# A change to a kernel

A Trainium2 kernel in raw Bass. Each change is traced through the code before it is run; then its result is given, and at the end why.

## The inputs

From the reference program:

~~~python
kernel_name = 'mk_macaron_d1_jaxref_r8_b0f5b7'
~~~

The reference program's inputs, by name, type and shape:

~~~text
L0_attn_x: float32 [16, 256, 128]
L0_attn_W_attn: float32 [128, 384]
L0_attn_b_attn: float32 [384]
L0_attn_W_proj: float32 [128, 128]
L0_attn_b_proj: float32 [128]
L0_ffn_Wg: float32 [16, 128]
L0_ffn_bg: float32 [16]
L0_ffn_Wgu: float32 [16, 128, 256]
L0_ffn_bgu: float32 [16, 256]
L0_ffn_Wd: float32 [16, 128, 128]
L0_ffn_bd: float32 [16, 128]
~~~

## The kernel

This version passes the check below. Parts that the changes do not touch are left out, as marked.

~~~python
from contextlib import ExitStack
import numpy as np
import concourse.bass as bass
from concourse import mybir
F32 = mybir.dt.float32
F32R = mybir.dt.float32r
BF16 = mybir.dt.bfloat16
I32 = mybir.dt.int32
U32 = mybir.dt.uint32
ALU = mybir.AluOpType
ACT = mybir.ActivationFunctionType
AX = mybir.AxisListType
P = 128
B, T, C = 16, 256, 128
N = B * T
NT = N // P
QUAD = 4
# ... lines 18 to 20 left out
E, TOPK, F = 16, 2, 128
ROW = C + 1
REGION = N + P
TILES = N * TOPK // P + E
UNROLL = 8
DUOS = UNROLL // 2
TURNS = TILES // UNROLL
ALPHA, LIMIT, EPS = 1.702, 7.0, 1e-5
ROUND = 1.5 * 2.0 ** 23
EW = 2 * F + C
# ... lines 31 to 33 left out
GRP = 4
QT = T // P
HALF = P // 2
PARTS = HALF // D
ROWS_V = HALF + D
SLOTS = 4
UNITS = SLOTS * GRP
TURNS_A = B // SLOTS
K_ID, K_TRI = 0, 128
# ... lines 43 to 50 left out
def shape_constants():
# ... lines 52 to 56 left out
    k[:, K_EW:K_EW + E] = np.arange(E) * EW
# ... lines 58 to 72 left out
class Chain:
    def __init__(self, eng, sem):
        self.eng, self.sem, self.count, self.turns = eng, sem, 0, 0
    def mark(self, ins):
        ins.then_inc(self.sem, 1)
        self.count += 1
        return self.count + self.turns
    def wait(self, value=None):
        self.eng.wait_ge(self.sem, self.count + self.turns if value is None else value)
    def begin(self, turn, per_turn):
        self.start, self.per_turn = self.count, per_turn
        self.turns = turn * per_turn
    def end(self, turns):
        assert self.count - self.start == self.per_turn, (self.count - self.start, self.per_turn)
        self.count = self.start + turns * self.per_turn
        self.turns = 0
def build_block(nc, x, w_g, b_g, w_gu, w_d, b_gu, b_d, b_attn, b_proj, w_attn, w_proj, konst, out):
    ctx = ExitStack()
    with ctx:
        def sb(name, shape, dt=F32):
            return ctx.enter_context(nc.sbuf_tensor(name, shape, dt))
        def sem(name):
            return ctx.enter_context(nc.semaphore(name))
        banks = ctx.enter_context(nc.psum_tensor("banks", [P, 8, 512], F32))
        bank = [banks[:, i, :] for i in range(8)]
        rows_dram = nc.dram_tensor("rows_by_expert", (P + E * REGION, ROW), F32, kind="Internal").ap()
        stack_dram = [[nc.dram_tensor(f"{n}_by_part{i}", (P, PARTS, QUAD * P), BF16, kind="Internal").ap() for i in range(2)] for n in "qk"]
        results_dram = nc.dram_tensor("results_by_token", ((N * TOPK + TILES * P), C), F32, kind="Internal").ap()
        xs = sb("x_resident", [P, QT + NT, C])
        xr = xs[:, QT:, :]
        kc = sb("konst_sb", [P, K_W])
        ident = kc[:, K_ID:K_ID + P]
        tri = sb("tri", [P, P], BF16)
        ones = sb("ones", [P, P], BF16)
        utri = sb("utri", [E, 2 * E], BF16)
        wg = sb("wg", [P, E])
        bg = sb("bg", [P, E])
        w_all = sb("w_experts", [P, E * EW])
        zeros = sb("zeros", [P, ROW])
        NB = E + 1
        bias_in = sb("bias_in", [NB, EW])
# ... lines 114 to 120 stand in the diff
        mv = sb("mv", [P, NT, 2])
        veps = sb("veps", [P, NT])
        rstd = sb("rstd", [P, NT])
        neghalf = sb("neghalf", [P, NT])
        xnT = sb("xnT", [P, 2, QUAD * P])
# ... lines 126 to 149 left out
        tabc = sb("tabc", [P, 2], I32)
        zrow = sb("zrow", [E, 1], I32)
        tab = sb("tab", [1, 2 * TILES + E], I32)
        xt = sb("xt", [P, UNROLL, ROW])
        goes_to = sb("goes_to", [P, UNROLL], I32)
# ... lines 155 to 161 stand in the diff
        w_out = sb("w_proj_sb", [P, C])
        bqk = sb("bqk", [P, 2])
        identb = sb("identb", [P, P], BF16)
        mask_q = sb("mask_q", [P, P], BF16)
        mask_k = sb("mask_k", [P, P], BF16)
# ... lines 167 to 173 left out
        parts = [sb(f"{n}_parts", [P, 3, QUAD * P], BF16) for n in "qk"]
        rest = [buf.rearrange("p a n f -> p (a n f)") for buf in (sig, upc)]
        stack = [sb(f"{n}_stack", [P, SLOTS // 2, H // 2, QUAD * P], BF16) for n in "qk"]
        mraw = sb("mraw", [P, QT, GRP])
        mrest = sb("mrest", [P, QT, GRP])
# ... lines 179 to 191 stand in the diff
            return f == 1 and q < MERGED
        def rows_of(f, q):
            return row_bufs[q % BUFS] if merged(f, q) else rows[:, QUAD * q:QUAD * q + QUAD, :, :]
        def xnT_of(f, q):
            return xT.rearrange("p a c -> p (a c)") if merged(f, q) else xnT[:, q % 2, :]
# ... lines 197 to 203 left out
        def read_until(s):
            return sum(2 * q + first <= s for q in range(MERGED) for first in (3, 5))
        last_results = vz.rearrange("p a w -> p (a w)")[:, 0:NT * TOPK * C].rearrange("p (n c) -> p n c", n=NT)
# ... lines 207 to 210 left out
        s_setup = sem("s_setup")
# ... lines 212 to 228 left out
        s_tab = sem("s_tab")
# ... lines 230 to 232 left out
        s_wts = sem("s_wts")
        s_xt = [sem(f"s_xt{i}") for i in range(UNROLL)]
        s_xTp = sem("s_xTp")
        s_goes = sem("s_goes")
        s_xT = sem("s_xT")
# ... lines 238 to 245 stand in the diff
        s_got = [sem(f"s_got{i}") for i in range(NQ)]
        s_comb = sem("s_comb")
        s_out = sem("s_out")
        s_watt = sem("s_watt")
        s_asetup = sem("s_asetup")
# ... lines 251 to 285 left out
        PAIRS = TILES // 2
        block = ctx.enter_context(nc.Block())
        def stack_all(sp):
            def stack_pair(turn, half):
                x = turn * 2 + half
                first = isinstance(x, int)
                scored = None if first else sp.snap(x * 8 - 8)
                for which in range(2):
                    sp.wait_ge(a_low[which], x + 1)
                    if which == 0 and not first:
                        sp.wait_ge(a_st, scored)
                    src, dst = parts[which], stack_dram[which][half]
                    if which == 0:
# ... lines 299 to 305 left out
                for which in range(2):
                    sp.wait_ge(a_spread[which], x * 48 + 48)
                    sp.dma_start(stack[which][:, half, :, :], stack_dram[which][half].rearrange("(m r) p t -> (r p) m t", m=H // 2)).then_inc(a_stack[half], 16)
            for half in range(2):
                stack_pair(0, half)
            with sp.Fori(1, TURNS_A) as t:
                for half in range(2):
                    stack_pair(t, half)
        def zero_tiles(eng, half):
            with eng.Fori(0, E // 8) as e:
                for r in registers(nc, eng, tab[0:1, bass.ds(e * 4 + (2 * TILES + half * E // 2), 4)], E * REGION):
                    eng.dma_start(rows_dram[bass.ds(r, P), :], zeros[:, :]).then_inc(s_zero, 16)
        @block.sync
        def _(sp):
# ... lines 320 to 325 left out
            sp.dma_start(bias_in[0:E, 0:2 * F], b_gu).then_inc(s_bias3, 16)
            sp.dma_start(bias_in[0:E, 2 * F:EW], b_d).then_inc(s_bias3, 16)
            sp.dma_start(bias_in[E:NB, 0:C], b_attn[2:3, :]).then_inc(s_bias3, 16)
            sp.dma_start(bias_in[E:NB, C:2 * C], b_proj).then_inc(s_bias3, 16)
            sp.dma_start(bias_in[E:NB, 2 * C:EW], b_proj).then_inc(s_bias3, 16)
# ... lines 331 to 337 stand in the diff
            sp.dma_start(w_out[:, :], w_proj).then_inc(s_watt, 16)
            for i in range(2):
                sp.dma_start(bqk[:, i:i + 1], b_attn[i:i + 1, :].rearrange("a c -> c a")).then_inc(s_watt, 16)
            for f in range(2):
                if f == 1:
                    stack_all(sp)
                sp.wait_ge(s_ends, f + 1)
                sp.dma_start(tab[0:1, 2 * TILES:2 * TILES + E], zrow[:, :]).then_inc(s_tab_ends, 16)
# ... lines 346 to 352 left out
                for k in range(2):
                    sp.dma_start(tab[0:1, k * TILES:(k + 1) * TILES], tabc[0:TILES, k:k + 1]).then_inc(s_tab, 16)
                sp.wait_ge(s_tab, 32 * (f + 1))
# ... lines 356 to 360 left out
                def rows_of_tiles(turn, u):
                    return registers(nc, sp, tab[0:1, bass.ds(turn * UNROLL + (TILES + u), 4)], E * REGION)
                def load_tile(r, u):
                    sp.dma_start(xt[:, u, :], rows_dram[bass.ds(r, P), :]).then_inc(s_xt[u], 16)
                for u in range(0, UNROLL, 4):
                    for i, r in enumerate(rows_of_tiles(0, u)):
                        load_tile(r, u + i)
                with sp.Fori(1, TURNS) as t:
                    for k in range(DUOS):
                        sp.wait_ge(s_goes, t * DUOS + (k + 1 - DUOS) + f * PAIRS)
# ... lines 371 to 374 left out
            for k in range(DUOS):
                sp.wait_ge(s_store[k], 32 * TURNS * 2)
            for q in range(1, NQ, 2):
                sp.dma_start(last_results[:, q * QUAD:(q + 1) * QUAD, :], results_t[:, q * QUAD:(q + 1) * QUAD, :]).then_inc(s_got[q], 16)
            for q in range(NQ):
                sp.wait_ge(s_comb, q + 1)
                sp.dma_start(out_t[:, QUAD * q:QUAD * q + QUAD, :], xr[:, QUAD * q:QUAD * q + QUAD, :]).then_inc(s_out, 16)
            sp.wait_ge(s_out, 16 * NQ)
        @block.gpsimd
# ... lines 384 to 389 stand in the diff
                    def load_results(x):
                        pool.dma_start(a_yg.rearrange("p (n k) c -> p n (k c)", n=QUAD), results_t[:, bass.ds(x * QUAD, QUAD), :]).then_inc(a_got, 16)
                    def root_of_pair(x):
                        pool.wait_ge(a_veps, x)
                        nc.gpsimd.tensor_tensor(a_rs[:, :], a_ve[:, :], neghalf[:, 0:QUAD], ALU.pow).then_inc(a_rstd, 1)
                    def parts_of_pair(x):
                        for which in range(2):
                            pool.wait_ge(s_pool, 2)
                            pool.wait_ge(a_rest[which], x)
                            nc.gpsimd.tensor_copy(parts[which][:, 1, :], rest[which][:, :]).then_inc(a_mid, 1)
                            pool.wait_ge(a_mid, x * 2 + (which - 3))
                            nc.gpsimd.tensor_tensor(parts[which][:, 2, :], rest[which][:, :], parts[which][:, 1, :],
                                                    ALU.subtract).then_inc(a_low[which], 1)
# ... lines 403 to 406 left out
                    with pool.Fori(2, B // 2) as x:
# ... lines 408 to 417 left out
                def scatter(q):
                    pool.wait_ge(s_pos, f * NQ + q + 1)
                    pool.wait_ge(s_copy, f * NQ + q + 1)
                    for i in range(QUAD):
                        for k in range(TOPK):
                            c = (QUAD * q + i) * TOPK + k
                            pool.indirect_dma_start(
                                out=rows_dram, out_offset=bass.IndirectOffsetOnAxis(ap=posi[:, c:c + 1], axis=0),
# ... lines 426 to 445 left out
                with pool.Fori(f * TURNS + 1, (f + 1) * TURNS + 1) as t:
                    for k in range(DUOS):
                        pool.wait_ge(s_pool, 2)
                        pool.wait_ge(s_ysb[k], t)
                        for i in range(2):
                            pool.indirect_dma_start(
                                out=results_dram, out_offset=bass.IndirectOffsetOnAxis(ap=goes_to[:, 2 * k + i:2 * k + i + 1], axis=0),
                                in_=ysb[:, k, i, :], in_offset=None).then_inc(s_store[k], 16)
                for k in range(DUOS):
                    pool.wait_ge(s_store[k], 32 * TURNS * (f + 1))
        def attention_scalar(act, router):
            def evac_xT(x):
                act.wait_ge(a_Tp, x + 1)
                nc.scalar.activation(xaT[:, :], bank[7][:, :], ACT.Identity).then_inc(a_xT, 1)
            def high(which, x):
                act.wait_ge(a_made[which], x + 1)
                beyond_first(act, a_spread[which], x * 48)
                nc.scalar.activation(parts[which][:, 0, :], bank[7][:, :], ACT.Identity, bias=bqk[:, which:which + 1]).then_inc(a_high[which], 1)
            def evac_v(x, half):
                act.wait_ge(a_v, x + 1)
                to = vz[:, half * 2 * QT * GRP:(half + 1) * 2 * QT * GRP, :].rearrange("p a (j w) -> p a j w", j=GRP)
                nc.scalar.activation(to[:, :, :, 0:D], bank[7][:, :].rearrange("p (a j d) -> p a j d", j=GRP, d=D), ACT.Identity).then_inc(a_vs, 1)
            def evac_max(t, s):
                n = t * UNITS + s
                act.wait_ge(a_mTp, n + 1)
                beyond_first(act, a_st, n - 1)
                nc.scalar.activation(mT[:, s % 2, :], bank[7][0:3 * GRP, 0:QT * P], ACT.Identity, scale=-1.0).then_inc(a_mT, 1)
            def exp(t, s):
                n = t * UNITS + s
                act.wait_ge(a_st, n + 1)
                nc.scalar.activation(pT[:, s % 2, :],
                                     banks[:, 3:6, :].rearrange("p a q -> p (a q)"), ACT.Exp, scale=SCALE).then_inc(a_exp, 1)
            def evac_sums(b):
                act.wait_ge(a_pv, (b + 1) * GRP)
                act.wait_ge(a_y, b * 2 + 2)
                nc.scalar.activation(ysum[:, :], bank[6][:, :], ACT.Identity).then_inc(a_ysum, 1)
# ... lines 482 to 508 left out
        def _(act):
            for f in range(2):
                def copy_rows(q):
                    act.wait_ge(s_xn, f * NQ + q + 1)
                    nc.scalar.activation(rows_of(f, q)[:, :, 1, 0:C], rows_of(f, q)[:, :, 0, 0:C], ACT.Identity).then_inc(s_copy, 1)
                def evac_xn(q):
# ... lines 515 to 519 left out
                    nc.scalar.activation(xnT_of(f, q), bank[7] if merged(f, q) else bank[q % 2], ACT.Identity).then_inc(s_xnT, 1)
                def router(t, s):
                    if isinstance(t, int) and t == TURNS_A - 1:
# ... lines 523 to 530 left out
                    evac_xn(q)
                act.wait_ge(s_mask, (f + 1) * NQ)
                nc.scalar.activation(wts[:, 0, :], gap[:, :], ACT.Sigmoid).then_inc(s_wts, 1)
                nc.scalar.activation(wts[:, 1, :], gap[:, :], ACT.Sigmoid, scale=-1.0).then_inc(s_wts, 1)
                act.wait_ge(s_tab_ends, 16 * (f + 1))
                if f == 0:
# ... lines 537 to 562 stand in the diff
                act.dma_start(last_results[:, q * QUAD:(q + 1) * QUAD, :], results_t[:, q * QUAD:(q + 1) * QUAD, :]).then_inc(s_got[q], 16)
        def attention_vector(dve, ch, router):
            def row(x, i):
                return xr[:, bass.ds(x * QUAD + i, 1), :].rearrange("p a c -> p (a c)")
            def combine(x):
                dve.wait_ge(a_got, (x + 1) * 16)
                for k in range(TOPK):
                    for i in range(QUAD):
                        last = nc.vector.scalar_tensor_tensor(out=row(x, i), in0=a_yg[:, TOPK * i + k, :], scalar=wts[:, k, bass.ds(x * QUAD + i, 1)],
                                                              in1=row(x, i), op0=ALU.mult, op1=ALU.add)
                        if k < TOPK - 1:
                            ch.mark(last)
                    if k < TOPK - 1:
                        ch.wait()
                last.then_inc(a_comb, 1)
            def settle():
                ch.wait()
                ch.mark(nc.vector.memset(spare[:, :], 0.0))
            def stats(x):
# ... lines 582 to 588 left out
                ch.wait()
                nc.vector.tensor_scalar(a_ve[:, :], a_mv[:, :, 1], EPS, None, ALU.add).then_inc(a_veps, 1)
            def normalise(x):
                dve.wait_ge(a_rstd, x + 1)
                beyond_first(dve, a_Tp, x)
                for i in range(QUAD):
                    last = nc.vector.tensor_scalar(xa[:, i, :], row(x, i), a_mv[:, i, 0:1], a_rs[:, i:i + 1], ALU.subtract, ALU.mult)
                last.then_inc(a_xn, 1)
            def split_rest(which, x):
                dve.wait_ge(a_high[which], x + 1)
                beyond_first(dve, a_low[which], x)
                nc.vector.scalar_tensor_tensor(out=rest[which][:, :], in0=bank[7][:, :], scalar=bqk[:, which:which + 1],
                                               in1=parts[which][:, 0, :], op0=ALU.add, op1=ALU.subtract).then_inc(a_rest[which], 1)
            def row_max(t, s):
                n = t * UNITS + s
                dve.wait_ge(a_s, n + 1)
                beyond_first(dve, a_mTp, n)
                ch.mark(nc.vector.tensor_reduce(mraw[:, 0, :], bank[0][:, :].rearrange("p (g k) -> p g k", g=GRP), AX.X, ALU.max))
                ch.mark(nc.vector.tensor_reduce(mraw[:, 1, :], banks[:, 1:3, :].rearrange("p a (g k) -> p (a g) k", g=2), AX.X, ALU.max))
                ch.wait()
                ch.mark(nc.vector.tensor_copy(mparts[:, :, 0, :], mraw[:, :, :]))
                ch.wait()
                ch.mark(nc.vector.tensor_tensor(mrest[:, :, :], mraw[:, :, :], mparts[:, :, 0, :], ALU.subtract))
                ch.wait()
                ch.mark(nc.vector.tensor_copy(mparts[:, :, 1, :], mrest[:, :, :]))
                ch.wait()
                nc.vector.tensor_tensor(mparts[:, :, 2, :], mrest[:, :, :], mparts[:, :, 1, :], ALU.subtract).then_inc(a_max, 1)
            def divide(b, half):
# ... lines 617 to 620 left out
                ch.wait()
                for i in range(2):
                    g, r = 2 * half + i, i * HALF
                    last = nc.vector.tensor_tensor(yT[g * 32:(g + 1) * 32, :], ysum[r:r + 32, c], rsum[r + 32:r + 64, c], ALU.mult)
                last.then_inc(a_y, 1)
            def add_attention(b):
                dve.wait_ge(a_proj, b + 2)
                rows = xs[:, bass.ds((b + 1) * QT, QT), :].rearrange("p n c -> p (n c)")
                nc.vector.tensor_tensor(rows, bank[7][:, 0:QT * C], rows, ALU.add).then_inc(a_x2, 1)
            for x in range(2):
# ... lines 631 to 633 left out
                if x == 0:
                    for which in range(2):
                        split_rest(which, 0)
                        dve.wait_ge(a_rest[which], 1)
                        ch.mark(nc.vector.tensor_copy(parts[which][:, 1, :], rest[which][:, :]))
                        ch.wait()
                        nc.vector.tensor_tensor(parts[which][:, 2, :], rest[which][:, :], parts[which][:, 1, :],
                                                ALU.subtract).then_inc(a_low[which], 1)
            row_max(0, 0)
            row_max(0, 1)
            def unit(t, s):
# ... lines 645 to 655 left out
                if steps.add is not None:
                    add_attention(steps.add)
# ... lines 658 to 666 left out
            add_attention(B - 1)
        @block.vector
        def _(dve):
            ch = Chain(dve, s_vec)
            def setup():
# ... lines 672 to 677 stand in the diff
                nc.vector.tensor_copy(mask_q[:, :], kc[:, K_MQ:K_MQ + P]).then_inc(s_asetup, 1)
                nc.vector.tensor_copy(mask_k[:, :], kc[:, K_MK:K_MK + P]).then_inc(s_asetup, 1)
                nc.vector.memset(zeros[:, C:ROW], float(2 * (N * TOPK + TILES * P))).then_inc(s_number, 1)
                nc.vector.memset(ysum[:, :], 1.0).then_inc(a_ysum, 1)
                nc.vector.memset(xs[:, 0:QT, :], 0.0).then_inc(s_asetup, 1)
                nc.vector.tensor_copy(select[:, :, :].rearrange("p a k -> p (a k)"), kc[0:3 * GRP, K_SEL:K_SEL + GRP * P]).then_inc(s_asetup, 1)
            for f in range(2):
                def stats(q):
# ... lines 686 to 691 left out
                    ch.wait()
                    for t in range(QUAD * q, QUAD * q + QUAD):
                        ch.mark(nc.vector.bn_aggr(mv[:, t, :], st6[:, t, :]))
                def variances(q0, q1):
                    ch.wait()
                    ts = slice(QUAD * q0, QUAD * q1)
                    nc.vector.tensor_scalar(veps[:, ts], mv[:, ts, 1], EPS, None, ALU.add).then_inc(s_veps, 1)
                def normalise(q):
                    if merged(f, q) and q >= BUFS:
                        dve.wait_ge(s_buf[q % BUFS], 16 * QUAD * TOPK * (q // BUFS))
                    nc.vector.tensor_copy(rows_of(f, q)[:, :, :, C], kc[:, K_NUM + q * QUAD * TOPK:K_NUM + (q + 1) * QUAD * TOPK].rearrange(
                        "p (n k) -> p n k", k=TOPK)).then_inc(s_number, 1)
                    dve.wait_ge(s_rstd, q // 2 + 3 if f == 1 else 1 if q < EARLY else 2)
                    for t in range(QUAD * q, QUAD * q + QUAD):
                        last = nc.vector.tensor_scalar(rows_of(f, q)[:, t - QUAD * q, 0, 0:C], xr[:, t, :], mv[:, t, 0:1], rstd[:, t:t + 1],
                                                       ALU.subtract, ALU.mult)
                    last.then_inc(s_xn, 1)
# ... lines 709 to 715 left out
                def after_read(q, what):
                    if merged(f, q):
                        dve.wait_ge(s_read, reads[what, q])
                    else:
                        ch.wait()
                def read_logits(q):
                    dve.wait_ge(s_logit, f * NQ + q + 1)
                    read(q, "logits", nc.vector.tensor_tensor(lg[:, q, :, :], logits_bank(f, q).rearrange("p (n e) -> p n e", n=QUAD),
                                                              bg[:, :].unsqueeze(1).to_broadcast([P, QUAD, E]), ALU.add))
                def top2(q):
# ... lines 726 to 729 left out
                    ch.wait()
# ... lines 731 to 733 left out
                    ch.wait()
                    ch.mark(nc.vector.tensor_copy(mif[:, ts, :], mi[:, ts, 0:TOPK]))
                    ch.wait()
# ... lines 737 to 740 left out
                    ch.wait()
                    ch.mark(nc.vector.tensor_tensor(mask[:, ts, :], oh[:, ts, 0, :], oh[:, ts, 1, :], ALU.add))
                    ch.wait()
                    ch.mark(nc.vector.tensor_reduce(msum[:, q, :], mask[:, ts, :].rearrange("p n e -> p e n"), AX.X, ALU.add))
                    ch.wait()
                    nc.vector.tensor_tensor(macc[:, q + 1, :], macc[:, q, :], msum[:, q, :], ALU.add).then_inc(s_mask, 1)
                def read_ranks(q):
                    dve.wait_ge(s_rank, f * NQ + q + 1)
                    read(q, "ranks", nc.vector.tensor_tensor(rank[:, q, :, :], ranks_bank(f, q).rearrange("p (n e) -> p n e", n=QUAD),
                                                             kc[:, K_BASE:K_BASE + E].unsqueeze(1).to_broadcast([P, QUAD, E]), ALU.add))
                def positions(q):
                    after_read(q, "ranks")
                    for k in range(TOPK):
                        ch.mark(nc.vector.tensor_tensor(
                            rsel[:, q, :, :].rearrange("p (n k) e -> p n k e", k=TOPK)[:, :, k, :],
                            oh[:, QUAD * q:QUAD * q + QUAD, k, :], rank[:, q, :, :], ALU.mult))
                    ch.wait()
                    cs = slice(QUAD * TOPK * q, QUAD * TOPK * (q + 1))
                    ch.mark(nc.vector.tensor_reduce(posf[:, cs], rsel[:, q, :, :], AX.X, ALU.add))
                    ch.wait()
                    nc.vector.tensor_copy(posi[:, cs], posf[:, cs]).then_inc(s_pos, 1)
                def split_biases():
                    dve.wait_ge(s_bias3, 80)
                    ch.mark(nc.vector.tensor_copy(bias_hi[:, :], bias_in[:, :]))
                    ch.wait()
                    ch.mark(nc.vector.tensor_tensor(bias_in[:, :], bias_in[:, :], bias_hi[:, :], ALU.subtract))
                    ch.wait()
                    ch.mark(nc.vector.tensor_copy(bias_mid[:, :], bias_in[:, :]))
                    ch.wait()
                    ch.mark(nc.vector.tensor_tensor(bias_in[:, :], bias_in[:, :], bias_mid[:, :], ALU.subtract))
                    ch.wait()
                    nc.vector.tensor_copy(bias_lo[:, :], bias_in[:, :]).then_inc(s_setup, 1)
                def router(t, s, before):
                    if not isinstance(t, int) or t < TURNS_A - 1:
# ... lines 775 to 829 left out
                nc.vector.tensor_scalar(zrow[:, :], bank[6][0:E, 0:1], kc[0:E, K_BASEP:K_BASEP + 1], None, ALU.add).then_inc(s_ends, 1)
                ch.mark(nc.vector.tensor_scalar(cnt[:, :], bank[6][0:E, 0:P], 1.0 / P, (P - 1.0) / P - 0.5 + 0.5 / P, ALU.mult, ALU.add))
                ch.wait()
                ch.mark(nc.vector.tensor_scalar(cntr[:, :], cnt[:, :], ROUND, None, ALU.add))
                ch.wait()
                nc.vector.tensor_scalar(ntile[:, :], cntr[:, :], -ROUND, None, ALU.add).then_inc(s_ntile, 1)
                dve.wait_ge(s_cum, f + 1)
                ch.mark(nc.vector.tensor_copy(cum[:, :], bank[7][:, 0:2 * E]))
                ch.wait()
                ch.mark(nc.vector.scalar_tensor_tensor(out=delta[:, :], in0=cum[:, E:2 * E], scalar=float(P),
                                                       in1=kc[:, K_BASE:K_BASE + E], op0=ALU.mult, op1=ALU.subtract))
                ch.mark(nc.vector.tensor_scalar(below[:, :], cum[:, :], kc[:, K_ROW:K_ROW + 1], None, ALU.is_le))
                ch.wait()
                ch.mark(nc.vector.tensor_tensor(hot[:, :], below[:, E:2 * E], below[:, 0:E], ALU.subtract))
                ch.mark(nc.vector.tensor_scalar(rowof[:, :], delta[:, :], -1.0, kc[:, K_ROW128:K_ROW128 + 1], ALU.mult, ALU.add))
                ch.wait()
                ch.mark(nc.vector.tensor_tensor(tmp2[:, 0, :], hot[:, :], kc[:, K_EW:K_EW + E], ALU.mult))
                ch.mark(nc.vector.tensor_tensor(tmp2[:, 1, :], hot[:, :], rowof[:, :], ALU.mult))
                ch.wait()
# ... lines 849 to 854 stand in the diff
                def gate(t, k):
                    n = t * DUOS + k + f * PAIRS
                    beyond_first(dve, s_store[k], (t + f * TURNS) * 32)
# ... lines 858 to 879 stand in the diff
                    dve.wait_ge(s_got[q], 16)
                    for k in range(TOPK):
                        for t in range(q * QUAD, (q + 1) * QUAD):
                            ins = nc.vector.scalar_tensor_tensor(out=xr[:, t, :], in0=last_results[:, t, k * C:(k + 1) * C],
                                                                 scalar=wts[:, k, t:t + 1], in1=xr[:, t, :], op0=ALU.mult, op1=ALU.add)
                            if k < TOPK - 1:
                                ch.mark(ins)
                        if k < TOPK - 1:
                            ch.wait()
                    ins.then_inc(s_comb, 1)
        def attention_tensor(pe, router):
            pe.wait_ge(s_watt, 64)
            pe.wait_ge(s_asetup, 5)
            def rows_T(x):
                pe.wait_ge(a_xn, x + 1)
                for i in range(QUAD):
                    last = nc.tensor.transpose(bank[7][:, i * P:(i + 1) * P], xa[:, i, :], ident)
                last.then_inc(a_Tp, 1)
            def project(which, x):
                if which == 0:
                    pe.wait_ge(a_xT, x + 1)
                nc.tensor.matmul(bank[7][:, :], w_in[:, which * C:(which + 1) * C], xaT[:, :], start=True, stop=True).then_inc(a_made[which], 1)
# ... lines 902 to 908 stand in the diff
                v, j = s // GRP, s % GRP
                r = j % 2 * HALF
                return slice(r, r + HALF), v // 2, 2 * g + j // 2, v % 2 * T
            def scores(t, s):
                n, v, j = t * UNITS + s, s // GRP, s % GRP
                if j == 0 and v % 2 == 0:
                    pe.wait_ge(a_stack[v // 2], (t + 1) * 32)
                beyond_first(pe, a_max, n)
# ... lines 917 to 926 left out
                for g in range(GRP):
                    r, pair, m, o = head(t, s, g)
                    for kt in range(QT):
                        c = g % 2 * T + kt * P
                        last = nc.tensor.matmul(bank[1 + g // 2][:, c:c + P], q[r, pair, m, o + P:o + T], k[r, pair, m, o + kt * P:o + (kt + 1) * P],
                                                start=False, stop=g % 2 == 1 and kt == 1)
                last.then_inc(a_s, 1)
            def max_T(t, s):
                n = t * UNITS + s
                pe.wait_ge(a_max, n + 1)
                for qt in range(QT):
                    last = nc.tensor.matmul(bank[7][0:3 * GRP, qt * P:(qt + 1) * P], mparts[:, qt, :, :].rearrange("p a g -> p (a g)"),
                                            identb[:, :], start=True, stop=True)
                last.then_inc(a_mTp, 1)
            def weights(t, s):
                n = t * UNITS + s
                pe.wait_ge(a_mT, n + 1)
                beyond_first(pe, a_exp, n)
# ... lines 945 to 957 left out
                for g in range(GRP):
                    r, pair, m, o = head(t, s, g)
                    last = nc.tensor.matmul(bank[5][:, g * P:(g + 1) * P], k[r, pair, m, o + P:o + T], q[r, pair, m, o + P:o + T],
                                            start=False, stop=g == GRP - 1)
                last.then_inc(a_st, 1)
            def weigh_values(t, s):
# ... lines 964 to 969 left out
                for g in range(GRP):
                    r, c = g % 2 * HALF, g // 2 * T
                    for kt in range(QT):
                        of_head = vz[:, (v * QT + kt) * GRP + g, j * HALF:(j + 1) * HALF]
                        w = pT[:, s % 2, g * T:(g + 1) * T] if kt == 0 else pT[:, s % 2, GRP * T + g * P:GRP * T + (g + 1) * P]
                        last = nc.tensor.matmul(bank[6][r:r + HALF, c + kt * P:c + T], of_head, w,
                                                start=j == 0 and g < 2 and kt == 0, stop=j == GRP - 1 and g >= 2 and kt == 1)
                last.then_inc(a_pv, 1)
            def project_out(b):
# ... lines 979 to 985 stand in the diff
            project(0, 0)
            pe.wait_ge(a_rest[0], 1)
            project(1, 0)
            pe.wait_ge(a_rest[1], 1)
            values(0)
# ... lines 991 to 1003 left out
            def last_turn(t):
                return isinstance(t, int) and t == TURNS_A - 1
# ... lines 1006 to 1012 left out
            def unit(t, s):
# ... lines 1014 to 1042 left out
                if last_turn(t) and any(router_step(s, first) is not None for first in (2, 3, 5)):
# ... lines 1044 to 1050 left out
        def _(pe):
            pe.wait_ge(s_const, 48)
            for f in range(2):
                def transposes(q):
# ... lines 1055 to 1058 left out
                    for i in range(QUAD):
                        last = nc.tensor.transpose(to[:, i * P:(i + 1) * P], rows_of(f, q)[:, i, 0, 0:C], ident)
                    last.then_inc(s_xnTp, 1)
                def logits(q):
                    pe.wait_ge(s_xnT, f * NQ + q + 1)
                    if q >= 2:
                        pe.wait_ge(s_mask, f * NQ + q - 1)
                    for i in range(QUAD):
                        last = nc.tensor.matmul(logits_bank(f, q)[:, i * E:(i + 1) * E], xnT_of(f, q)[:, i * P:(i + 1) * P], wg[:, :],
                                                start=True, stop=True)
# ... lines 1069 to 1075 stand in the diff
                    o = ranks_bank(f, q)
                    nc.tensor.matmul(o, tri[:, :], mask[:, QUAD * q:QUAD * q + QUAD, :].rearrange("p n e -> p (n e)"), start=True, stop=False)
                    for i in range(QUAD - 1):
                        n = QUAD - 1 - i
                        nc.tensor.matmul(o[:, (i + 1) * E:].rearrange("p (n e) -> p n e", n=n), ones[:, :],
                                         mask[:, QUAD * q + i, :].unsqueeze(1).to_broadcast([P, n, E]), start=False, stop=False)
                    nc.tensor.matmul(o.rearrange("p (n e) -> p n e", n=QUAD), ones[:, :],
# ... lines 1083 to 1093 left out
                    if q < NQ:
                        transposes(q)
                        logits(q)
                    if q > f * MERGED:
                        ranks(q - 1)
# ... lines 1099 to 1108 stand in the diff
                    if key not in held:
# ... lines 1110 to 1149 stand in the diff
        b = t * SLOTS + v
        last = isinstance(t, int) and t == TURNS_A - 1
        half = v // 2
        self.half = 1 - half
        def pair(ahead):
            x = t * 2 + half + ahead
            return x if not isinstance(x, int) or x < B // 2 else None
        self.scores_next = not last or s + 2 < UNITS
        self.max_next = not last or s + 1 < UNITS
        self.q = self.k = self.v = self.x = self.sums = self.project = None
        self.divide = self.add = self.combine = self.normalise = None
# ... lines 1161 to 1172 left out
        if j == 0 and (not isinstance(b, int) or b > 0):
# ... lines 1174 to 1176 left out
        if j == 3:
            self.project = self.add = b - 1
def after(t, s, ahead):
    return t + (s + ahead) // UNITS, (s + ahead) % UNITS
def attention_loop(eng, unit, chain):
    unit(0, 0)
    with eng.Fori(0, TURNS_A - 1) as t:
        if chain:
            chain[0].begin(t, chain[1])
        for s in range(1, UNITS + 1):
            unit(t, s)
    if chain:
        chain[0].end(TURNS_A - 1)
    for s in range(1, UNITS):
        unit(TURNS_A - 1, s)
ATT_CHAIN = 116
def registers(nc, eng, table, most):
    return nc.values_load_multi_w_load_instructions(table, engines=[eng.engine], min_val=0, max_val=most,
                                                    skip_runtime_bounds_check_because="the table is made on the chip")[1]
# ... lines 1196 to 1203 stand in the diff
            turn, k2 = t + pair // DUOS, pair % DUOS
            if isinstance(turn, int) and not from_turn <= turn < to_turn:
                continue
            step(turn, k2)
    def turn(t):
        for k in range(DUOS):
            slot(t, k, 0, TURNS)
# ... lines 1211 to 1218 stand in the diff
    import concourse.bacc as bacc
    from concourse.bass_utils import run_bass_kernel_spmd
    w = {k: np.asarray(v) for k, v in inputs.items()}
    parts = {
        "x": w["L0_attn_x"].reshape(N, C),
        "w_g": w["L0_ffn_Wg"].T,
        "b_g": w["L0_ffn_bg"],
        "w_gu": w["L0_ffn_Wgu"].reshape(E, C, F, 2).transpose(1, 0, 3, 2).reshape(C, E * 2 * F),
        "w_d": w["L0_ffn_Wd"].transpose(1, 0, 2).reshape(F, E * C),
        "b_gu": w["L0_ffn_bgu"].reshape(E, F, 2).transpose(0, 2, 1).reshape(E, 2 * F),
        "b_d": w["L0_ffn_bd"],
        "b_attn": w["L0_attn_b_attn"].reshape(3, C),
        "b_proj": w["L0_attn_b_proj"].reshape(1, C),
# ... lines 1232 to 1240 left out
    out = nc.dram_tensor("out", (N, C), F32, kind="ExternalOutput").ap()
# ... lines 1242 to 1244 left out
~~~

## The check

Each version is built for the chip and then run in the instruction-level simulator with its race detector on. The run must end, and the outputs must be finite and agree with the reference within bounds. A version can fail by a data race, a semaphore race, a deadlock, NaN or inf, wrong values, a read of memory that it has not written, or a refusal by the build. The simulator fills memory that was never written with NaN and refuses most reads of bytes that still belong to an earlier tile.

## Change 1, to the kernel above

~~~diff
--- before.py
+++ after.py
@@ -114,7 +114,7 @@
         bias_hi = sb("bias_hi", [NB, EW], BF16)
         bias_mid = sb("bias_mid", [NB, EW], BF16)
         bias_lo = sb("bias_lo", [NB, EW], BF16)
-        bias3 = sb("bias3", [3, NB * EW], BF16)
+        bias3 = sb("bias3", [P, NB * EW], BF16)
         vz = sb("values_spread", [P, SLOTS * QT * GRP, GRP * ROWS_V])
         rows = vz.rearrange("p a w -> p (a w)")[:, 0:NT * TOPK * ROW].rearrange("p (n k c) -> p n k c", n=NT, k=TOPK)
         st6 = sb("st6", [P, NT, 6])
@@ -155,7 +155,10 @@
         xT = sb("xT", [P, 2, 2 * P])
         sig = sb("sig", [P, 2, 2, F])
         upc = sb("upc", [P, 2, 2, F])
-        gT = sb("gT", [P, 2, 2 * P])
+        spare_rows = sb("row_buf", [P, QUAD * TOPK * ROW])
+        gT = spare_rows[:, 0:DUOS * 2 * P].rearrange("p (k f) -> p k f", k=DUOS)
+        spread = sb("spread", [P, P])
+        share = sb("share", [P, P], BF16)
         ysb_rows = sb("ysb", [P, QUAD * TOPK * ROW])
         ysb = ysb_rows[:, 0:UNROLL * C].rearrange("p (k i c) -> p k i c", k=DUOS, i=2)
         w_in = sb("w_attn_sb", [P, 3 * C])
@@ -179,13 +182,14 @@
         mparts = sb("mparts", [P, QT, 3, GRP], BF16)
         mT = sb("mT", [3 * GRP, 2, QT * P], BF16)
         pT = sb("pT", [P, 2, 3 * GRP * P])
+        w_tile = pT.rearrange("p a w -> p (a w)").rearrange("p (u w) -> p u w", u=UNROLL)
         ysum = sb("ysum", [P, QT * 2 * P])
         rsum = sb("rsum", [P, QT * 2 * P])
         yT = sb("yT", [P, QT * P])
         spare = sb("spare", [P, 1])
         yg_rows = sb("yg", [P, QUAD * TOPK, ROW])
         a_yg = yg_rows.rearrange("p n c -> p (n c)")[:, 0:QUAD * TOPK * C].rearrange("p (n c) -> p n c", c=C)
-        row_bufs = [buf.rearrange("p (n k) c -> p n k c", k=TOPK) for buf in (xt, yg_rows, sb("row_buf", [P, QUAD * TOPK, ROW]))]
+        row_bufs = [buf.rearrange("p (n k) c -> p n k c", k=TOPK) for buf in (xt, yg_rows, spare_rows.rearrange("p (n c) -> p n c", c=ROW))]
         row_bufs.append(ysb_rows.rearrange("p (n k c) -> p n k c", n=QUAD, k=TOPK))
         BUFS = len(row_bufs)
         def merged(f, q):
@@ -238,8 +242,10 @@
         s_gu = sem("s_gu")
         s_sig = sem("s_sig")
         s_gated = sem("s_gated")
-        s_gTp = sem("s_gTp")
-        s_gT = sem("s_gT")
+        s_bzero = sem("s_bzero")
+        s_fix = sem("s_fix")
+        s_fixed = sem("s_fixed")
+        s_w = sem("s_w")
         s_y = sem("s_y")
         s_ysb = [sem(f"s_ysb{k}") for k in range(DUOS)]
         s_store = [sem(f"s_store{k}") for k in range(DUOS)]
@@ -331,7 +337,8 @@
             w_of_expert = w_all.rearrange("p (e w) -> p e w", e=E)
             sp.dma_start(w_of_expert[:, :, 0:2 * F], w_gu.rearrange("p (e w) -> p e w", e=E)).then_inc(s_wexp, 16)
             sp.dma_start(w_of_expert[:, :, 2 * F:EW], w_d.rearrange("p (e w) -> p e w", e=E)).then_inc(s_wexp, 16)
-            sp.wait_ge(s_setup, 2)
+            sp.wait_ge(s_bzero, 1)
+            sp.wait_ge(s_setup, 4)
             for r, part in enumerate((bias_hi, bias_mid, bias_lo)):
                 sp.dma_start(bias3[r:r + 1, :].rearrange("a (e w) -> a e w", e=NB), part[:, :]).then_inc(s_bias3, 16)
             sp.dma_start(w_in[:, :], w_attn).then_inc(s_watt, 16)
@@ -384,6 +391,7 @@
         def _(pool):
             nc.gpsimd.memset(zeros[:, 0:C], 0.0).then_inc(s_pool, 1)
             nc.gpsimd.memset(neghalf[:, :], -0.5).then_inc(s_pool, 1)
+            nc.gpsimd.memset(bias3[:, :], 0.0).then_inc(s_bzero, 1)
             pool.wait_ge(s_pool, 2)
             for f in range(2):
                 if f == 1:
@@ -537,26 +545,29 @@
                     act.wait_ge(s_pool, 1)
                     act.wait_ge(s_number, 1)
                 zero_tiles(act, 1)
+                act.wait_ge(s_tab, 32 * (f + 1))
+                if f == 0:
+                    act.wait_ge(s_fixed, E // 2)
+                experts = {}
+                def copy_weights(t, k):
+                    n = t * DUOS + k + f * PAIRS
+                    key = (t if isinstance(t, int) else str(t), k // 2)
+                    if key not in experts:
+                        experts[key] = registers(nc, act, tab[0:1, bass.ds(t * UNROLL + k // 2 * 4, 4)], (E - 1) * EW)
+                    beyond_first(act, s_y, n - (DUOS - 1))
+                    for i in range(2):
+                        last = nc.scalar.activation(w_tile[:, 2 * k + i, :], w_all[:, bass.ds(experts[key][k % 2 * 2 + i], EW)], ACT.Identity)
+                    last.then_inc(s_w, 1)
                 def evac_x(t, k):
                     n = t * DUOS + k + f * PAIRS
                     act.wait_ge(s_xTp, n + 1)
-                    nc.scalar.activation(xT[:, k % 2, :], bank[k % 2][:, 0:2 * P], ACT.Identity).then_inc(s_xT, 1)
+                    nc.scalar.activation(xT[:, k % 2, :], bank[k % 2][:, 0:2 * P], ACT.Identity, bias=1.0).then_inc(s_xT, 1)
                 def sigmoid(t, k):
                     n = t * DUOS + k + f * PAIRS
                     act.wait_ge(s_gu, n + 1)
-                    nc.scalar.activation(sig[:, k % 2, :, :], bank[2 + k % 2][:, :].rearrange("p (n w) -> p n w", n=2)[:, :, 0:F],
+                    nc.scalar.activation(sig[:, k % 2, :, :].rearrange("p n f -> p (n f)"), bank[2 + k % 2][:, 0:2 * P],
                                          ACT.Sigmoid, scale=ALPHA).then_inc(s_sig, 1)
-                def evac_g(t, k):
-                    n = t * DUOS + k + f * PAIRS
-                    act.wait_ge(s_gTp, n + 1)
-                    nc.scalar.activation(gT[:, k % 2, :], bank[4 + k % 2][:, 0:2 * P], ACT.Identity).then_inc(s_gT, 1)
-                def evac_y(t, k):
-                    n = t * DUOS + k + f * PAIRS
-                    act.wait_ge(s_y, n + 1)
-                    beyond_first(act, s_store[k], (t + f * TURNS) * 32)
-                    nc.scalar.activation(ysb[:, k, :, :].rearrange("p n c -> p (n c)"), bank[6 + k % 2][:, 0:2 * P],
-                                         ACT.Identity).then_inc(s_ysb[k], 1)
-                expert_pipeline(act, evac_x, sigmoid, evac_g, evac_y)
+                expert_pipeline(act, (1, evac_x), (2, sigmoid), (0, copy_weights))
             for k in range(DUOS):
                 act.wait_ge(s_store[k], 32 * TURNS * 2)
             for q in range(0, NQ, 2):
@@ -672,6 +683,8 @@
                 dve.wait_ge(s_const, 48)
                 nc.vector.tensor_copy(tri[:, :], kc[:, K_TRI:K_TRI + P]).then_inc(s_setup, 1)
                 ch.mark(nc.vector.memset(ones[:, :], 1.0))
+                nc.vector.memset(spread[:, :], -1.0 / C).then_inc(s_setup, 1)
+                nc.vector.memset(share[:, :], 1.0 / C).then_inc(s_setup, 1)
                 ch.mark(nc.vector.tensor_copy(utri[:, :], kc[0:E, K_U:K_U + 2 * E]))
                 ch.mark(nc.vector.memset(macc[:, :, :], 0.0))
                 nc.vector.tensor_copy(identb[:, :], ident).then_inc(s_asetup, 1)
@@ -849,6 +862,12 @@
                 ch.mark(nc.vector.tensor_reduce(tabf[:, :], tmp2[:, :, :], AX.X, ALU.add))
                 ch.wait()
                 nc.vector.tensor_copy(tabc[:, :], tabf[:, :]).then_inc(s_table, 1)
+                if f == 0:
+                    w_of = w_all.rearrange("p (e w) -> p e w", e=E)
+                    for n in range(E // 2):
+                        dve.wait_ge(s_fix, n + 1)
+                        nc.vector.tensor_tensor(w_of[:, 2 * n:2 * n + 2, 0:2 * F], bank[n % 4].rearrange("p (n w) -> p n w", n=2),
+                                                w_of[:, 2 * n:2 * n + 2, 0:2 * F], ALU.add).then_inc(s_fixed, 1)
                 dve.wait_ge(s_wts, 2 * (f + 1))
                 ch.mark(nc.vector.tensor_scalar(wts[:, :, :], wts[:, :, :], 0.5, None, ALU.mult))
                 ch.wait()
@@ -858,22 +877,18 @@
                     dve.wait_ge(s_sig, n + 1)
                     nc.vector.tensor_tensor(goes_to[:, 2 * k:2 * k + 2], xt[:, 2 * k:2 * k + 2, C],
                                             kc[:, bass.ds(t * UNROLL + (K_NONE + 2 * k), 2)], ALU.min).then_inc(s_goes, 1)
-                    gu = bank[2 + k % 2][:, :].rearrange("p (n w) -> p n w", n=2)
-                    ch.mark(nc.vector.scalar_tensor_tensor(out=sig[:, k % 2, :, :], in0=gu[:, :, 0:F], scalar=LIMIT,
-                                                           in1=sig[:, k % 2, :, :], op0=ALU.min, op1=ALU.mult))
-                    ch.mark(nc.vector.tensor_scalar(upc[:, k % 2, :, :], gu[:, :, F:2 * F], LIMIT, -LIMIT, ALU.min, ALU.max))
-                    ch.wait()
-                    nc.vector.scalar_tensor_tensor(out=upc[:, k % 2, :, :], in0=upc[:, k % 2, :, :], scalar=1.0,
-                                                   in1=sig[:, k % 2, :, :], op0=ALU.add, op1=ALU.mult).then_inc(s_gated, 1)
-                ch.begin(0, 2 * DUOS)
-                for k in range(DUOS):
-                    gate(0, k)
-                ch.end(1)
-                with dve.Fori(1, TURNS) as t:
-                    ch.begin(t - 1, 2 * DUOS)
-                    for k in range(DUOS):
-                        gate(t, k)
-                ch.end(TURNS - 1)
+                    gu = bank[2 + k % 2]
+                    gated, ups = (buf[:, k % 2, :, :].rearrange("p n f -> p (n f)") for buf in (sig, upc))
+                    ch.mark(nc.vector.scalar_tensor_tensor(out=gated, in0=gu[:, 0:2 * P], scalar=LIMIT, in1=gated, op0=ALU.min, op1=ALU.mult))
+                    ch.mark(nc.vector.tensor_scalar(ups, gu[:, 2 * P:4 * P], LIMIT, -LIMIT, ALU.min, ALU.max))
+                    ch.wait()
+                    nc.vector.scalar_tensor_tensor(out=gT[:, k, :], in0=ups, scalar=1.0, in1=gated, op0=ALU.add, op1=ALU.mult).then_inc(s_gated, 1)
+                def evac_y(t, k):
+                    n = t * DUOS + k + f * PAIRS
+                    dve.wait_ge(s_y, n + 1)
+                    beyond_first(dve, s_store[k], (t + f * TURNS) * 32)
+                    nc.vector.tensor_copy(ysb[:, k, :, :].rearrange("p n c -> p (n c)"), bank[6 + k % 2][:, 0:2 * P]).then_inc(s_ysb[k], 1)
+                expert_pipeline(dve, (2, gate), (4, evac_y), chain=(ch, 2))
                 if f == 0:
                     continue
                 for q in range(NQ):
@@ -902,7 +917,7 @@
             def values(x):
                 for i in range(QUAD):
                     o = bank[7][:, i * C:(i + 1) * C]
-                    nc.tensor.matmul(o, ones[0:3, :], bias3[:, E * EW:E * EW + C], start=True, stop=False)
+                    nc.tensor.matmul(o, ones[0:3, :], bias3[0:3, E * EW:E * EW + C], start=True, stop=False)
                     last = nc.tensor.matmul(o, xaT[:, i * P:(i + 1) * P], w_in[:, 2 * C:3 * C], start=False, stop=True)
                 last.then_inc(a_v, 1)
             def head(t, s, g):
@@ -979,7 +994,7 @@
                 pe.wait_ge(a_y, b * 2 + 4)
                 for i in range(QT):
                     o = bank[7][:, i * C:(i + 1) * C]
-                    nc.tensor.matmul(o, ones[0:3, :], bias3[:, E * EW + C:E * EW + 2 * C], start=True, stop=False)
+                    nc.tensor.matmul(o, ones[0:3, :], bias3[0:3, E * EW + C:E * EW + 2 * C], start=True, stop=False)
                     last = nc.tensor.matmul(o, yT[:, i * P:(i + 1) * P], w_out[:, :], start=False, stop=True)
                 last.then_inc(a_proj, 1)
             rows_T(0)
@@ -1069,7 +1084,7 @@
                     last.then_inc(s_logit, 1)
                 def ranks(q):
                     if q == 0 and f == 0:
-                        pe.wait_ge(s_setup, 1)
+                        pe.wait_ge(s_setup, 3)
                     pe.wait_ge(s_mask, f * NQ + q + 1)
                     if q >= 2:
                         pe.wait_ge(s_pos, f * NQ + q - 1)
@@ -1099,10 +1114,18 @@
                 nc.tensor.matmul(bank[6][0:E, 0:P], macc[:, NQ, :], ones[:, :], start=True, stop=True).then_inc(s_count, 1)
                 pe.wait_ge(s_ntile, f + 1)
                 nc.tensor.matmul(bank[7][:, 0:2 * E], ntile[:, :], utri[:, :], start=True, stop=True).then_inc(s_cum, 1)
-                pe.wait_ge(s_tab, 32 * (f + 1))
                 if f == 0:
                     pe.wait_ge(s_wexp, 32)
                     pe.wait_ge(s_bias3, 80 + 48)
+                    for n in range(E // 2):
+                        if n >= 4:
+                            pe.wait_ge(s_fixed, n - 3)
+                        for i in range(2):
+                            o, at = bank[n % 4][:, i * 2 * F:(i + 1) * 2 * F], (2 * n + i) * EW
+                            nc.tensor.matmul(o, share[0:3, :], bias3[0:3, at:at + 2 * F], start=True, stop=False)
+                            last = nc.tensor.matmul(o, spread[:, :], w_all[:, at:at + 2 * F], start=False, stop=True)
+                        last.then_inc(s_fix, 1)
+                pe.wait_ge(s_tab, 32 * (f + 1))
                 held = {}
                 def offsets(t, k):
                     key = (t if isinstance(t, int) else str(t), k // 2)
@@ -1110,40 +1133,39 @@
                         held[key] = registers(nc, pe, tab[0:1, bass.ds(t * UNROLL + k // 2 * 4, 4)], (E - 1) * EW)
                     return held[key][k % 2 * 2:k % 2 * 2 + 2]
                 def turn_x(t, k):
-                    n = t * DUOS + k + f * PAIRS
                     for i in range(2):
                         pe.wait_ge(s_xt[2 * k + i], (t + 1 + f * TURNS) * 16)
                     for i in range(2):
                         last = nc.tensor.transpose(bank[k % 2][:, i * P:(i + 1) * P], xt[:, 2 * k + i, 0:C], ident)
                     last.then_inc(s_xTp, 1)
+                def down_bias(t, k):
+                    e = offsets(t, k)
+                    beyond_first(pe, s_ysb[(k + 2) % DUOS], t + (k // 2 + f * TURNS))
+                    for i in range(2):
+                        nc.tensor.matmul(bank[6 + k % 2][:, i * C:(i + 1) * C], ones[:, :], bias3[:, bass.ds(e[i] + 2 * F, C)], start=i == 0, stop=False)
                 def gate_up(t, k):
                     n = t * DUOS + k + f * PAIRS
-                    e = offsets(t, k)
+                    pe.wait_ge(s_w, n + 1)
                     pe.wait_ge(s_xT, n + 1)
+                    beyond_first(pe, s_gated, n - 1)
                     for i in range(2):
-                        o = bank[2 + k % 2][:, i * 2 * F:(i + 1) * 2 * F]
-                        nc.tensor.matmul(o, ones[0:3, :], bias3[:, bass.ds(e[i], 2 * F)], start=True, stop=False)
-                        last = nc.tensor.matmul(o, xT[:, k % 2, i * P:(i + 1) * P], w_all[:, bass.ds(e[i], 2 * F)],
-                                                start=False, stop=True)
+                        for which in range(2):
+                            for h in range(2):
+                                at = which * 2 * P + i * P
+                                last = nc.tensor.matmul(bank[2 + k % 2][h * HALF:(h + 1) * HALF, at:at + P],
+                                                        w_tile[:, 2 * k + i, which * F + h * HALF:which * F + (h + 1) * HALF],
+                                                        xT[:, k % 2, i * P:(i + 1) * P], start=True, stop=True)
                     last.then_inc(s_gu, 1)
-                def turn_g(t, k):
+                def down(t, k):
                     n = t * DUOS + k + f * PAIRS
                     pe.wait_ge(s_gated, n + 1)
                     for i in range(2):
-                        last = nc.tensor.transpose(bank[4 + k % 2][:, i * P:(i + 1) * P], upc[:, k % 2, i, :], ident)
-                    last.then_inc(s_gTp, 1)
-                def down(t, k):
-                    n = t * DUOS + k + f * PAIRS
-                    e = offsets(t, k)
-                    pe.wait_ge(s_gT, n + 1)
-                    beyond_first(pe, s_ysb[(k + 2) % DUOS], t + (k // 2 + f * TURNS))
-                    for i in range(2):
-                        o = bank[6 + k % 2][:, i * C:(i + 1) * C]
-                        nc.tensor.matmul(o, ones[0:3, :], bias3[:, bass.ds(e[i] + 2 * F, C)], start=True, stop=False)
-                        last = nc.tensor.matmul(o, gT[:, k % 2, i * P:(i + 1) * P], w_all[:, bass.ds(e[i] + 2 * F, C)],
-                                                start=False, stop=True)
+                        for h in range(2):
+                            last = nc.tensor.matmul(bank[6 + k % 2][h * HALF:(h + 1) * HALF, i * C:(i + 1) * C],
+                                                    gT[:, k, i * P + h * HALF:i * P + (h + 1) * HALF],
+                                                    w_tile[:, 2 * k + i, 2 * F:EW], start=False, stop=i == 1)
                     last.then_inc(s_y, 1)
-                expert_pipeline(pe, turn_x, gate_up, turn_g, down)
+                expert_pipeline(pe, (1, turn_x), (4, down_bias), (2, gate_up), (4, down))
 class Steps:
     def __init__(self, t, s):
         v, j = s // GRP, s % GRP
@@ -1196,8 +1218,7 @@
 def beyond_first(eng, sem, value):
     if not isinstance(value, int) or value > 0:
         eng.wait_ge(sem, value)
-def expert_pipeline(eng, first, second, third, fourth):
-    steps = ((0, first), (1, second), (3, fourth), (2, third))
+def expert_pipeline(eng, *steps, chain=None):
     def slot(t, k, from_turn, to_turn):
         for behind, step in steps:
             pair = k - behind
@@ -1211,8 +1232,12 @@
     turn(0)
     turn(1)
     with eng.Fori(2, TURNS) as t:
+        if chain:
+            chain[0].begin(t - 2, chain[1] * DUOS)
         turn(t)
-    for k in range(len(steps) - 1):
+    if chain:
+        chain[0].end(TURNS - 2)
+    for k in range(max(behind for behind, _ in steps)):
         slot(TURNS, k, 0, TURNS)
 _OUT = (B, T, C)
 def kernel(**inputs):
~~~

### Trace

1. Hunks, in order.
   - `bias3` grows from 3 to 128 partitions.
   - `gT` becomes a view of the new `spare_rows`, four pair slots. `spread` (fp32) and `share` (bf16) are new.
   - `w_tile` is a view of `pT`, and `row_bufs[2]` a view of `spare_rows`.
   - Semaphores `s_bzero`, `s_fix`, `s_fixed` and `s_w` come; `s_gTp` and `s_gT` go.
   - Sync waits `s_bzero` 1 and `s_setup` 4. Pool clears `bias3`.
   - ScalarE waits `s_tab` and `s_fixed`, copies weights into `w_tile`, adds 1.0 in `evac_x`, and loses `evac_g` and `evac_y`.
   - VectorE fills `spread` and `share`, adds banks 0 to 3 into `w_all`, writes `gT` directly and takes over `evac_y`.
   - `values` and `project_out` slice `bias3[0:3]`. `ranks` waits `s_setup` 3.
   - TensorE gains a fix block on banks 0 to 3, moves its `s_tab` wait below it, and computes gate/up transposed in 64-row halves. `turn_g` goes; `down_bias` comes.
   - `expert_pipeline` takes (delay, step) pairs and a chain.

2. Shapes and space. `pT` holds 2 × 1536 = 3072 fp32, and 8 × 384 = 3072, so `w_tile` fits with EW = 384. `gT` needs 4 × 256 = 1024 of the 1032 words in `spare_rows`. The old `gT` freed 2048 bytes a partition; `spread` and `share` take 768. `bias3` keeps its bytes per partition, since fewer rows already reserve all partitions. Space shrinks.

3. Is the algebra right? Rows are normalised, so their sum over C is 0. With x+1 as input and weights w + d, the product is x·w + Σw + C·d. The fix gives d = (b − Σw)/C from `share` = 1/C and `spread` = −1/C, leaving x·w + b. 1/128 is exact in bf16. Padding rows produce other numbers, but they go to dump rows. Values agree.

4. Setup semaphores. `s_setup` rises by `tri`, `spread`, `share` and `bias_lo`, all on VectorE: 4 at the sync wait, 3 at `ranks`. VectorE is strict FIFO, and `bias_lo` is behind several waits. `bias3` is cleared by Pool, with `s_bzero` waited for before the three row DMAs. TensorE's `80 + 48` covers both before the full-height read `bias3[:, bass.ds(e[i] + 2 * F, C)]`. No unwritten rows.

5. Pipeline on TensorE: pair n has `turn_x` in slot n+1, `gate_up` in n+2, `down_bias` and `down` in n+4.
   - Bank k%2: `turn_x(n)` follows `gate_up(n-2)` of slot n, which waited `s_xT` n−1. Closed.
   - `xT`: `evac_x(n)` waits for `turn_x(n)`, which is behind `gate_up(n-2)`. Closed, as matmuls complete in program order.
   - Banks 2, 3: `beyond_first(pe, s_gated, n - 1)` covers the gate of pair n−2, itself after its sigmoid.
   - `w_tile`: `beyond_first(act, s_y, n - (DUOS - 1))`, so for n = 4, `s_y` 1 means pair 0's `down` is done. Closed.
   - `gT[:, k, :]`: `gate(n)` needs `s_gu` of pair n, issued after `down(n-4)`. Closed.
   - Banks 6, 7: for (t=1, k=0), `down_bias` waits `s_ysb[2]` ≥ 1, pair 2, the previous user of bank 6. For (1, 2) it waits `s_ysb[0]` ≥ 2. Closed.

6. Accumulation flags. `down_bias` uses `start` only for i=0 over all quadrants; i=1 finds its bits clear and overwrites; `down` then adds in both 64-row halves. The Trainium skill's PSUM page describes exactly this idiom: one `first_mm` in the bank, later groups in disjoint columns. `gate_up` has single-matmul groups, so cleared bits harm nothing.

7. Progress and chain. Two marks per gate, four gates per turn, `chain[1] * DUOS` = 8; `begin(t - 2, 8)` and `end(TURNS - 2)` match ten turns with two unrolled. Slot n on ScalarE needs `down(n-4)` for its copy, which needs only gate n−4. No cycle. For the fix block, VectorE's `s_ntile` lets TensorE past, `s_cum` lets VectorE past, then `s_fix`/`s_fixed` alternate. The weight loads and `bias3` are issued by sync earlier. No cycle there either.

8. Fix block, entry. Are older readers of banks 0 to 3 finished? TensorE has waited `s_ntile`. The printed VectorE lines from `zrow` onward contain no logits or ranks read, so those precede `s_ntile` in its queue. `evac_xn` was consumed by `logits`. Closed.

9. Fix block, middle. n = 0 to 3 write banks 0 to 3 without waiting. n = 4 waits `s_fixed` 1 before bank 0 again; n = 7 waits `s_fixed` 4 before bank 3. When TensorE leaves, VectorE is known to have finished only the adds n = 0 to 3. Adds 4, 5, 6 and 7 still have to read banks 0, 1, 2 and 3.

10. Fix block, exit. What does TensorE wait for next on those banks? First `pe.wait_ge(s_tab, 32)`. It comes from the sync DMAs of `tabc`, signalled by `s_table`, which VectorE raises before its first `dve.wait_ge(s_fix, n + 1)`. So `s_tab` says nothing of adds 4 to 7.
    In slot 1, `turn_x(0, 0)` waits `s_xt[0]` and `s_xt[1]` at 16 and transposes into `bank[0][:, 0:256]`. Those loads come from sync after its own waits. Lines 356 to 360 there are left out, but the diff does not touch them, so they cannot name the new `s_fixed`. The scatters behind the rows wait `s_pos` and `s_copy`, raised before the fix.

11. Does ScalarE close it? `act.wait_ge(s_fixed, E // 2)` precedes `copy_weights`, and `gate_up` waits `s_w`. That orders banks 2 and 3 and the `w_all` reads, because `gate_up(0,0)` runs in slot 2. But `turn_x(0, 0)` in slot 1 is earlier than every `s_w` wait, and `turn_x(0, 1)` in slot 2 is placed before `gate_up(0, 0)` in the step list. Neither carries any `s_fixed` edge. So add n=4 reading all 512 columns of bank 0 is unordered with the write of its first 256, and n=5 with bank 1 likewise. The PSUM page also warns that a TensorE write and a VectorE read on one bank × quadrant raise a collision.
    In practice the scatter may take longer than four adds, but lateness is not an order.

12. Remaining places. At the attention boundary, `exp` overwrites `pT` only after `a_st`, which is behind TensorE's `down`; `rows_T(0)` waits `a_xn`, which is behind VectorE's last `evac_y`. `row_buf` is used by `merged` only at f = 1. The `bias=1.0` immediate is within what the activation takes. In the add, one operand is PSUM and one SBUF, which is legal.

13. Weighing: one fault stands, the missing edge from VectorE's adds 4 and 5 to the first two `turn_x` transposes. Everything else closes. The race detector is expected to report an unordered PSUM read and write on bank 0. The doubt left is whether an unseen line orders sync's first loads after those adds.

Verdict before the run: it fails with a data race (chance of passing: 23 in 100).

### Result

The version failed with a data race.

~~~text
PsumBankConflict: PSUM bank conflict (core 0): PE WRITE(banks) and the earlier DVE READ(banks) both use PSUM bank 0, partitions 0-31, and nothing orders them: the earlier instruction is DVE instruction #302 and engine PE is only synchronized with DVE instructions through #301.
Prior Instruction I-2682 : DVE TensorTensor wait:S[s_fix]>=5 out=[dt.float32@w_experts_set+3072:[[6144, 128], [384, 2], [1, 256]]] in=[dt.float32@banks_set:[[4096, 128], [1, 512]], dt.float32@w_experts_set+3072:[[6144, 128], [384, 2], [1, 256]]] op=AluOpType.add  update:S[s_fixed]++1
Current Instruction I-4817 :  PE Matmult wait:S[s_xt1]>=16 out=[dt.float32@banks_set:[[4096, 128], [1, 128]]] in=[dt.float32@konst_sb_set:[[1251, 128], [1, 128]], dt.float32@xt_set:[[1032, 128], [1, 128]]] start_tensor_calc=True stop_tensor_calc=True is_transpose=True tile_size=(128, 128) tile_position=(0, 0) 
~~~

## Trying a fix

Steps 10 and 11 found it: DVE #302, waiting `s_fix` >= 5, is add n=4 on bank 0; the PE transpose waiting `s_xt1` >= 16 is `turn_x(0, 0)`. TensorE needs `s_fixed` at E // 2 once, after its fix loop, covering `turn_x(0, 1)` too.

~~~diff
--- before.py
+++ after.py
@@ -1126,4 +1126,5 @@
                             last = nc.tensor.matmul(o, spread[:, :], w_all[:, at:at + 2 * F], start=False, stop=True)
                         last.then_inc(s_fix, 1)
+                    pe.wait_ge(s_fixed, E // 2)
                 pe.wait_ge(s_tab, 32 * (f + 1))
                 held = {}
~~~

The wait stands before every transpose of the pipeline, so all eight adds have read banks 0 to 3 by then. VectorE's adds need only `s_fix`, which TensorE has already raised, so no cycle appears, and no count changes. The remaining risk is a second fault hidden behind this early stop: the pipeline, the `pT` and `row_buf` views and the second pass have not run yet. Their printed waits appear to close. Chance of passing: 82 in 100.

The patched version passed the check.

The run confirms that the patched version passes the check; it was not run on a chip. The patch cures the fault and keeps the whole change, but orders slightly more than needed: `turn_x(0, 0)` needs add 4 alone, and can no longer run beside adds 5 to 7.

## Why change 1 failed

A wait that trails a rotation over PSUM banks by its depth leaves the last round of readers open; the next writer of those banks must still be ordered after them, directly or through another engine. The rule comes from the message's words "nothing orders them".

Before the change no fix block read banks 0 to 3. Their earlier VectorE reads likely precede `s_ntile`, as step 8 argues, and TensorE waits for that count.

On a chip harm is possible: the PSUM page says a TensorE write and a VectorE read on one bank and quadrant at once raise `PSUM_COLLISION`, with mostly wrong data read, here into `w_all`. Whether the two overlap in time there was not run.

The trace in hindsight. The cause was reached as forecast, and steps 9 to 11 decided it.

Two other steps say too much. Step 3 says that padding rows produce other numbers; the padding rows that `zero_tiles` clears also sum to 0, so they give Σw + C·d = b as before. Step 7 says that `down(n-4)` needs only gate n−4; in TensorE's queue it also stands behind `turn_x(n-1)`, `down_bias(n-4)` and `gate_up(n-2)`, whose waits are met by earlier slots, so there is still no cycle.

Step 10 takes the `s_table` wait in sync from left-out lines, and it argues that unseen lines cannot name `s_fixed`. The result settles that doubt for bank 0: TensorE had no edge from add 4. The same gap on bank 1, add 5 against `turn_x(0, 1)`, was not reported; the wait in the patched version covers it as well. Step 8 leans on the unprinted `logits_bank` and `ranks_bank`.

To carry over. When a new loop rotates PSUM banks with a wait that trails by the rotation depth, check what covers the last round of readers before the next user of those banks. A full wait on another engine helps only where its signal reaches the writer before that write.
